# A change to a kernel

A Trainium2 kernel in raw Bass. Each change is traced through the code before it is run; then its result is given, and at the end why.

## The inputs

From the reference program:

~~~python
kernel_name = 'mk_adj_resnorm_d2_adj_r2_2f5a1f'
_drawn_inputs = setup_inputs
def setup_inputs(seed: int=0):
    np.random.seed(seed)
    _w = jnp.asarray
    def _rec_inputs():
        import jax
        import jax.numpy as jnp
        _gk = jax.random.key(seed)
        x = -9.806e-05 + 1 * jax.random.normal(jax.random.fold_in(_gk, 1), (4096, 64), jnp.float32)
        _a = jax.random.bernoulli(jax.random.fold_in(_gk, 2), 0.000488281, (4096, 4096))
        _a = jnp.logical_or(_a, jnp.swapaxes(_a, -1, -2))
        _a = jnp.logical_or(_a, jnp.eye(4096, dtype=bool))
        adj = _a.astype(jnp.int32)
        return (x, adj)
    x, adj = _rec_inputs()
    def _L0_gnn_setup():
        import jax, jax.numpy as jnp
        import numpy as np
        N = 4096
        D = 64
        NEG_INF = -9000000000000000.0
        LEAKY_SLOPE = 0.01
        key = jax.random.key(seed)
        k1, k2, k3 = jax.random.split(key, 3)
        h = jax.random.normal(k1, (N, D), dtype=jnp.float32)
        adj = jax.random.randint(k2, (N, N), 0, 2, dtype=jnp.int32)
        bound = float(np.sqrt(6.0 / (2 * D + 1)))
        a = jax.random.uniform(k3, (2 * D, 1), dtype=jnp.float32, minval=-bound, maxval=bound)
        return {'h': h, 'adj': adj, 'a': a}
    _L0_gnn_all = _L0_gnn_setup()
    _L0_gnn_in = {k: v for k, v in _L0_gnn_all.items() if k in ('a',)}
    del _L0_gnn_all
    def _L1_gnn_setup():
        import jax, jax.numpy as jnp
        import numpy as np
        ALPHA = 0.2
        NEG_INF = -9000000000000000.0
        key = jax.random.key(seed)
        k1, k2, k3, k4 = jax.random.split(key, 4)
        N, F_IN, F_OUT = (512, 64, 64)
        h = jax.random.normal(k1, (N, F_IN), dtype=jnp.float32)
        adj = jax.random.randint(k2, (N, N), 0, 2, dtype=jnp.int32)
        lim_W = 1.414 * np.sqrt(6.0 / (F_IN + F_OUT))
        W = jax.random.uniform(k3, (F_IN, F_OUT), minval=-lim_W, maxval=lim_W, dtype=jnp.float32)
        lim_a = 1.414 * np.sqrt(6.0 / (2 * F_OUT + 1))
        a = jax.random.uniform(k4, (2 * F_OUT, 1), minval=-lim_a, maxval=lim_a, dtype=jnp.float32)
        return {'h': h, 'adj': adj, 'W': W, 'a': a}
    _L1_gnn_all = _L1_gnn_setup()
    _L1_gnn_in = {k: v for k, v in _L1_gnn_all.items() if k in ('W', 'a')}
    del _L1_gnn_all
    return {'x': x, 'adj': adj, 'L0_gnn_a': _L0_gnn_in['a'], 'L1_gnn_W': _L1_gnn_in['W'], 'L1_gnn_a': _L1_gnn_in['a']}
def setup_inputs(seed=0):
    import zlib
    import numpy as np
    out = dict(_drawn_inputs(seed))
    spreads = {}
    factors = {}
    for name, (base, spread) in spreads.items():
        noise = np.random.default_rng([zlib.crc32(name.encode()), seed]).standard_normal(out[name].shape)
        drawn = base * np.exp(spread * noise) if base else spread * noise
        out[name] = jnp.asarray(drawn.astype(out[name].dtype))
    for name, factor in factors.items():
        out[name] = (out[name] * factor).astype(out[name].dtype)
    return out
~~~

## The kernel

This version passes the check below. Parts that the changes do not touch are left out, as marked.

~~~python
from contextlib import ExitStack
import concourse.bass as bass
from concourse import mybir
P = 128
N = 4096
F = 64
NQ = 8
TI = 4
KB = 8
NB = 4
ROWS = TI * P
KP = 2
NU = KB // KP
UW = KP * P
LEAD = 2
FD = F + 1
PD = F + 2
SPLIT = 3
WC = SPLIT * FD
SR = 4
MR = 2
SLOPE = (0.01, 0.2)
EPS = 1e-5
BELOW, ABOVE = -40.0, 20.0
LEAST = 1e-30
WORD = 0xFFFFFFFF
NOT_BINARY = 0xC7C7C7C7
EPI = (13, 17)
EARLY = 5
STAGED = 2
LOOKS = (3, 4, 5, 6)
LATE_LOOKS = {2: (2, 4, 6), NQ - 1: (1,)}
LATE = 13
WEIGH = 2
XP = 4
MEAN_STEPS = (1, 2, 4, 5)
ALU = mybir.AluOpType
ACT = mybir.ActivationFunctionType
AX = mybir.AxisListType
F32 = mybir.dt.float32
BF16 = mybir.dt.bfloat16
FP8 = mybir.dt.float8e4
I32 = mybir.dt.int32
U32 = mybir.dt.uint32
U16 = mybir.dt.uint16
U8 = mybir.dt.uint8
I8 = mybir.dt.int8
def fast_attention(nc, x, adj, a0, w1, a1, x1_dram, out, flag, stored):
    with ExitStack() as ctx:
        def sb(name, shape, dt):
            return ctx.enter_context(nc.sbuf_tensor(name, shape, dt))
        def ps(name, shape, dt):
            return ctx.enter_context(nc.psum_tensor(name, shape, dt))
        def sem(name):
            return ctx.enter_context(nc.semaphore(name))
# ... lines 56 to 59 left out
        pos = sb("pos", [P, MR, ROWS, NB], I8)
        wmov = sb("wmov", [P, KB * NB, 2 * WC], BF16)
        vsum = sb("vsum", [P, 2, F], F32)
        val = sb("val", [P, KB * NB, FD], F32)
# ... lines 64 to 91 left out
        def spare(q, half):
            flat = mask_t[:, q, :, :, :].rearrange("p k t i -> p (k t i)").bitcast(F32)
            return flat[:, half * NQ * TI * F:(half + 1) * NQ * TI * F].rearrange("p (t d) -> p t d", d=F)
# ... lines 95 to 129 left out
        rows_turned = sem("rows_turned")
        xt_set = sem("xt_set")
        projected = sem("projected")
        grp_set = sem("grp_set")
        scur_set = sem("scur_set")
        spread = sem("spread")
        stat_set = sem("stat_set")
        stat_turned = sem("stat_turned")
        gst_set = sem("gst_set")
        max_spread = sem("max_spread")
        cmax_set = sem("cmax_set")
        dcen_set = sem("dcen_set")
        b_set = sem("b_set")
        scen_set = sem("scen_set")
        a_set = sem("a_set")
        w_prod = [sem(f"w_prod{i}") for i in range(2)]
        w_vec = sem("w_vec")
        w_act = sem("w_act")
        limits = sem("limits")
        ok_set = sem("ok_set")
        ok_turned = sem("ok_turned")
        flag_set = sem("flag_set")
        val_summed = sem("val_summed")
        mean_ps = sem("mean_ps")
        mean_set = sem("mean_set")
        signs = sem("signs")
        negs = sem("negs")
        poss = sem("poss")
        mm_done = sem("mm_done")
        acc_ready = sem("acc_ready")
        acc_free = sem("acc_free")
        pdone = [sem(f"pdone{i}") for i in range(2)]
        recips = sem("recips")
        bn_part = sem("bn_part")
        bn_done = sem("bn_done")
        elu_exp = sem("elu_exp")
        tile_summed = sem("tile_summed")
# ... lines 167 to 188 left out
        def staged(g):
            c0 = first_staged + g * NB * 2 * WC
            return staged_words[:, c0:c0 + NB * 2 * WC]
        def steps_of(g):
            c0 = first_staged + g * NB * 2 * WC
            return range(c0 // (2 * TI * P), (c0 + NB * 2 * WC - 1) // (2 * TI * P) + 1)
        def is_staged(layer, g):
            return layer == 1 and g < STAGED
        def parts_of(layer, g):
            if g % 2 == 0:
                return split[:, :, :, :, :]
            return staged_split if is_staged(layer, g) else other_split[layer]
        def weights_of(layer, g):
            if is_staged(layer, g):
                return staged(g).rearrange("p (b c) -> p b c", b=NB)
            return wmov[:, NB * g:NB * g + NB]
        def top_of(layer, g):
            return parts_of(layer, g).rearrange("p b s r c -> p (b s r c)").bitcast(BF16)\
                .rearrange("p (b s r c h) -> p b s r c h", b=NB, s=2, r=2, h=2)[:, :, :, :, :, 1]
# ... lines 208 to 218 left out
        def wide(col, c):
            return col.unsqueeze(2).broadcast_to([P, TI, c])
        def later(count):
            return not isinstance(count, int) or count > 0
        def apart(eng, count):
            if not isinstance(count, int):
                eng.nop(nofuse=True)
        def is_first(q):
            return isinstance(q, int) and q == 0
        def is_second(q):
            return isinstance(q, int) and q == 1
        def is_last_but_one(q):
            return isinstance(q, int) and q == NQ - 2
        def is_last(q):
            return isinstance(q, int) and q == NQ - 1
        def all_supertiles(eng, body):
            for layer in range(2):
                body(layer, 0)
                body(layer, 1)
                with eng.Fori(0, (NQ - 4) // 2) as i:
                    body(layer, 2 * i + 2)
                    body(layer, 2 * i + 3)
                body(layer, NQ - 2)
                body(layer, NQ - 1)
        def s_lots(layer, q):
            return 6 if layer else 2 if q < 2 else 4
        def ahead(layer, q, k, steps):
            if layer == 1 or is_last(q) and k + steps >= KB:
                return None
            return q + (k + steps) // KB, (k + steps) % KB
        def before(layer, q):
            if is_first(q):
                return None if layer == 0 else (0, NQ - 1, NQ - 1)
            return layer, q - 1, NQ * layer + q - 1
        def multiply(eng, ops, layer, g):
            n = NQ * layer + g
            cs = slice(NB * g, NB * g + NB)
            if layer == 1:
                eng.wait_ge(grp_set, 3 * (g + 1))
                eng.wait_ge(b_set, 4 if g < EARLY else 2 * (g - EARLY) + 6)
                if g % 2 and not is_staged(1, g):
                    eng.wait_ge(turned, KB * (NQ - 1) + 6)
            elif g:
                eng.wait_ge(poss, max(g - 1, 1))
            if n > 1:
                eng.wait_ge(w_vec, WEIGH * (n - 1))
                eng.wait_ge(w_act, n - 1)
            ops.tensor_tensor(parts_of(layer, g)[:, :, :, 0, :], val[:, cs, :].unsqueeze(2).broadcast_to([P, NB, 2, FD]),
                              bcol[:, :, cs].rearrange("p s b -> p b s").unsqueeze(3).broadcast_to([P, NB, 2, FD]),
                              ALU.mult).then_inc(w_prod[g % 2], 1)
        def epilogue_sums(eng, ops, layer, q, Q):
            done, base = pdone[layer], EPI[layer] * q
            numf, tmpf = num[:, :, 0:F], tmp[:, :, 0:F]
            eng.wait_ge(acc_free, TI * (Q + 1))
            eng.wait_ge(a_set, s_lots(layer, q))
            ops.tensor_tensor(num, part[:, :, 0, :], wide(acol[:, layer, 0, q, :], FD), ALU.mult)\
                .then_inc(done, 1)
            ops.tensor_tensor(tmp, part[:, :, 1, :], wide(acol[:, layer, 1, q, :], FD), ALU.mult)\
                .then_inc(done, 1)
            eng.wait_ge(done, base + 2)
            ops.tensor_tensor(num, num, tmp, ALU.add).then_inc(done, 1)
# ... lines 280 to 316 left out
        def epilogue_norm(eng, ops, layer, q, Q):
            done, end = pdone[layer], EPI[layer] * (q + 1)
            numf = num[:, :, 0:F]
            eng.wait_ge(bn_done, TI * (Q + 1))
            apart(eng, q)
            ops.tensor_scalar(var, mv[:, :, 1], EPS, None, ALU.add).then_inc(done, 1)
            eng.wait_ge(done, end - 3)
            if ops is nc.gpsimd:
                ops.tensor_tensor(rstd, var, mhalf, ALU.pow).then_inc(done, 1)
            ops.tensor_tensor(numf, numf, wide(mv[:, :, 0], F), ALU.subtract).then_inc(done, 1)
        def epilogue_end(eng, ops, layer, q, Q):
            done, end = pdone[layer], EPI[layer] * (q + 1)
            numf = num[:, :, 0:F]
            eng.wait_ge(done, end - 1)
            if later(Q):
                eng.wait_ge(stored, 16 * Q)
            if layer == 1:
                eng.wait_ge(rows_turned, NQ)
            elif later(q):
                eng.wait_ge(rows_turned, q)
            ops.tensor_tensor(xout[:, :, :], numf, wide(rstd, F), ALU.mult).then_inc(done, 1)
        block = ctx.enter_context(nc.Block())
        @block.sync
        def _(sp):
# ... lines 341 to 346 left out
            def store(layer, q):
                sp.wait_ge(pdone[layer], EPI[layer] * (q + 1))
                sp.dma_start((x1_v if layer == 0 else out_v)[q], xout[:, :, :].rearrange("p t d -> p (t d)"))\
                    .then_inc(stored, 16)
            def load_resid(q):
                if later(q):
                    sp.wait_ge(pdone[1], EPI[1] * q - 4)
                sp.wait_ge(stored, 16 * NQ)
                sp.dma_start(resid[:, :, :].rearrange("p t d -> p (t d)"), x1_v[q]).then_inc(res_landed, 16)
            def move_weights(g):
                sp.wait_ge(w_vec, WEIGH * (NQ + g + 1))
                sp.wait_ge(w_act, NQ + g + 1)
                sp.wait_ge(mm_done, KB * (NQ - 1) + g + 1)
                sp.dma_start(wmov[:, NB * g:NB * g + NB].rearrange("p b c -> p (b c)"), staged(g)).then_inc(moved[g], 16)
            def body(layer, q):
                if layer == 0 and is_last(q):
                    for g in range(STAGED):
                        move_weights(g)
                if before(layer, q) is not None:
                    store(*before(layer, q)[0:2])
                if layer == 1:
                    load_resid(q)
            all_supertiles(sp, body)
            sp.wait_ge(out_end, 1)
            sp.dma_start(out_v[NQ - 1], xout[:, :, :].rearrange("p t d -> p (t d)")).then_inc(stored, 16)
        @block.gpsimd
        def _(pool):
# ... lines 374 to 379 left out
            nc.gpsimd.affine_select(out=ident[:, :], in_=ident[:, :], compare_op=ALU.not_equal, fill=1.0,
                                    base=0, pattern=[[-1, P]], channel_multiplier=1).then_inc(ident_set, 1)
            nc.gpsimd.memset(val[:, :, F:FD], 1.0).then_inc(ones_col, 1)
            nc.gpsimd.memset(proj[:, :, :], 0.0).then_inc(proj_zero, 1)
            pool.wait_ge(ones_set, 3)
            def load_adj(q, u):
                if later(q):
                    pool.wait_ge(turned, KB * (q - 1) + KP * (u + 1))
                nc.gpsimd.dma_start(enc8[:, u, :, :], adj_v[q, u]).then_inc(adj_landed[u], 16)
# ... lines 389 to 412 left out
            def body(layer, q):
                done = before(layer, q)
                stages = {0: epilogue_sums, 1: epilogue_empty_rows, 2: epilogue_divide, 4: epilogue_norm,
                          5: epilogue_end}
                loads = {0: (0,), 2: (1,), 4: (2,), 6: (3,)} if layer == 0 and not (is_first(q) or is_last(q)) else {}
                groups = {}
                if layer == 0 and is_last_but_one(q):
                    groups = {3: (0,), 5: (1,)}
                if layer == 0 and is_last(q):
                    groups = {3: (2,), 5: (3, 4, 5)}
                for k in range(KB):
                    for u in loads.get(k, ()):
                        load_adj(q + 1, u)
                    if done is not None and k in stages:
                        stages[k](pool, nc.gpsimd, *done)
                    for g in groups.get(k, ()):
                        multiply(pool, nc.gpsimd, 1, g)
                    if layer == 0 and k == 3 and q >= 2:
                        add_values(q - 2)
            def change_layers():
                add_values(NQ - 2)
                multiply(pool, nc.gpsimd, 1, 6)
                pool.wait_ge(pdone[0], EPI[0] * NQ - 3)
                nc.gpsimd.tensor_tensor(rstd, var, mhalf, ALU.pow).then_inc(pdone[0], 1)
                multiply(pool, nc.gpsimd, 1, 7)
                add_values(NQ - 1)
            def add_values(g):
                pool.wait_ge(grp_set, 3 * g + 1)
                v = val[:, NB * g:NB * g + NB, 0:F]
                if g == 0:
                    nc.gpsimd.tensor_tensor(vsum[:, :, :], v[:, 0:2], v[:, 2:4], ALU.add).then_inc(val_summed, 1)
                else:
                    for h in range(2):
                        pool.wait_ge(val_summed, 2 * g - 1 + h)
                        nc.gpsimd.tensor_tensor(vsum[:, :, :], vsum[:, :, :], v[:, 2 * h:2 * h + 2], ALU.add)\
                            .then_inc(val_summed, 1)
            for layer in range(2):
                for q in range(NQ):
                    if layer == 1 and is_first(q):
                        change_layers()
                    else:
                        body(layer, q)
            pool.wait_ge(mean_set, 2)
            pool.wait_ge(lone_set, 1)
# ... lines 457 to 462 left out
        def _(act):
# ... lines 464 to 474 left out
            def exps_of_d(layer, c0, c1, n):
                act.wait_ge(dcen_set, n + 1)
                nc.scalar.activation(bcol[:, 0, c0:c1], dcen[:, c0:c1], ACT.Exp).then_inc(b_set, 1)
                nc.scalar.activation(bcol[:, 1, c0:c1], dcen[:, c0:c1], ACT.Exp, scale=SLOPE[layer])\
                    .then_inc(b_set, 1)
            def exps_of_s(layer, q0, q1):
                act.wait_ge(scen_set, s_lots(layer, q0))
                for side, scale in ((0, 1 - SLOPE[layer]), (1, SLOPE[layer] - 1)):
                    nc.scalar.activation(acol[:, layer, side, q0:q1, :].rearrange("p q t -> p (q t)"),
                                         scen[:, side, TI * q0:TI * q1], ACT.Exp, scale=scale).then_inc(a_set, 1)
            def keep_parts(layer, g):
                n = NQ * layer + g
                w = weights_of(layer, g).rearrange("p b (s c) -> p b s c", s=2)[:, :, :, 0:2 * FD]
                if layer == 1 and not is_staged(1, g):
                    act.wait_ge(mm_done, KB * (NQ - 1) + g + 1)
                act.wait_ge(w_vec, WEIGH * n + 1)
                nc.scalar.copy(w, top_of(layer, g).rearrange("p b s r c -> p b s (r c)")).then_inc(w_act, 1)
            def copy_turned(g):
                act.wait_ge(rows_turned, g + 1)
                if later(g):
                    act.wait_ge(projected, g)
                apart(act, g)
                nc.scalar.copy(xt[:, :, :], pg[:, 0:TI * F].rearrange("p (h i) -> p h i", i=P)).then_inc(xt_set, 1)
            def group_values(g):
                act.wait_ge(projected, g + 1)
                apart(act, g)
                v = pg[:, 0:TI * PD].rearrange("p (b c) -> p b c", c=PD)
                vv = val[:, :, :].rearrange("p (g b) c -> p g b c", b=NB)
                dd = dcol[:, 1, :].rearrange("p (g b) -> p g b", b=NB)
                nc.scalar.copy(vv[:, g, :, 0:F], v[:, :, 0:F]).then_inc(grp_set, 1)
                nc.scalar.copy(dd[:, g, :], v[:, :, F]).then_inc(grp_set, 1)
                nc.scalar.copy(scol[:, 1, g, :], v[:, :, F + 1]).then_inc(grp_set, 1)
            def elu(q):
                act.wait_ge(pdone[1], EPI[1] * q + 9)
                nc.scalar.activation(tmp[:, :, 0:F], tmp[:, :, 0:F], ACT.Exp).then_inc(elu_exp, 1)
            def compare(layer, q, k):
                Q = NQ * layer + q
# ... lines 512 to 526 left out
            def body(layer, q):
                done = before(layer, q)
                for k in range(KB):
# ... lines 530 to 533 left out
                    compare(layer, q, k)
                    if layer == 0 and is_first(q):
                        if k == 0:
                            exps_of_d(0, 0, KB * NB, 0)
                        else:
                            keep_parts(0, k - 1)
                        if k == KB - 1:
                            keep_parts(0, k)
                        if k == 6:
                            exps_of_s(0, 0, 2)
                    if layer == 0 and is_second(q) and k == KB - 1:
                        exps_of_s(0, 2, NQ)
                    if layer == 0 and is_last_but_one(q):
                        if k == 3:
                            exps_of_d(1, 0, NB * EARLY, 1)
                        if k == 6:
                            keep_parts(1, 0)
                    if layer == 0 and is_last(q):
                        if k == 4:
                            exps_of_d(1, NB * EARLY, NB * (EARLY + 1), 2)
                        if k == 6:
                            keep_parts(1, 2)
                    if layer == 1 and is_first(q):
                        if k == 0:
                            group_values(NQ - 2)
                        if k == 2:
                            exps_of_d(1, NB * (NQ - 2), NB * (NQ - 1), 3)
                        if k in (0, 1, 6, 7):
                            keep_parts(1, {0: 4, 1: 5, 6: 6, 7: 7}[k])
                    if layer == 1 and is_second(q) and k == 1:
                        exps_of_s(1, 0, NQ)
                    if layer == 0 and done is not None and k == 0 and not is_second(q):
                        group_values(q - 2)
                    if layer == 0 and done is not None and k == KB - 1:
                        copy_turned(done[1])
                        if is_last(q) or is_last_but_one(q):
                            keep_parts(1, 3 if is_last(q) else 1)
                    if done is not None and done[0] == 1 and k == 5:
                        elu(done[1])
            all_supertiles(act, body)
            act.wait_ge(pdone[1], EPI[1] * (NQ - 1))
            for t in range(TI - 1):
                act.wait_ge(tile_summed, t + 1)
                nc.scalar.activation(num[:, t, :], part[:, t, 0, :], ACT.Copy, scale=acol[:, 1, 0, NQ - 1, t:t + 1])\
                    .then_inc(side_scaled, 1)
            act.wait_ge(low_end, 1)
            nc.scalar.activation(tmp[:, :, 0:F], tmp[:, :, 0:F], ACT.Exp).then_inc(elu_exp, 1)
        @block.vector
        def _(dve):
            def look(n):
                dve.wait_ge(masked, KP * (n + 1))
                dve.wait_ge(looked, n + 1)
                nc.vector.scalar_tensor_tensor(odd[:, :], mask_pairs[:, n, :], NOT_BINARY, odd[:, :],
                                               ALU.bitwise_and, ALU.bitwise_or).then_inc(looked, 1)
            def extract(q, k):
                dve.wait_ge(turned, KB * q + k + 1)
                if is_last(q):
                    if k == 0:
                        dve.wait_ge(w_act, NQ + STAGED)
                    for g in range(STAGED):
                        if k == steps_of(g)[0]:
                            dve.wait_ge(moved[g], 16)
                apart(dve, q)
                nc.vector.tensor_scalar(mask_t[:, q, k, :, :], tb[:, :, :].bitcast(U32), WORD, None,
                                        ALU.bitwise_and).then_inc(masked, 1)
            def over_rows(a, tiles):
                return a.unsqueeze(1).broadcast_to([P, tiles, F])
            def find_max(layer, chunks):
                nc.vector.tensor_reduce(stat[:, 0:1], dcol[:, layer, 0:chunks], AX.X, ALU.max).then_inc(stat_set, 1)
            def spread_max(layer):
                dve.wait_ge(stat_turned, layer + 1)
                nc.vector.tensor_reduce(gst[0:1, 0:1], pg[0:1, 0:P], AX.X, ALU.max).then_inc(gst_set, 1)
            def centre(layer, c0, c1):
                dve.wait_ge(cmax_set, layer + 1)
                nc.vector.tensor_scalar(dcen[:, c0:c1], dcol[:, layer, c0:c1], cmax[:, layer, 0:1], ABOVE,
                                        ALU.subtract, ALU.min).then_inc(dcen_set, 1)
            def take_max(layer):
                dve.wait_ge(max_spread, layer + 1)
                nc.vector.tensor_copy(cmax[:, layer, 0:1], pg[:, P:P + 1]).then_inc(cmax_set, 1)
            def clip_s(layer, q0, q1):
                flat, cs = scol[:, layer, q0:q1, :].rearrange("p q t -> p (q t)"), slice(TI * q0, TI * q1)
                nc.vector.tensor_scalar(scen[:, 0, cs], flat, cmax[:, layer, 0:1], 0.0, ALU.add, ALU.min)\
                    .then_inc(scen_set, 1)
                nc.vector.tensor_scalar(scen[:, 1, cs], flat, cmax[:, layer, 0:1], 0.0, ALU.add, ALU.max)\
                    .then_inc(scen_set, 1)
            def sum_s(q0, q1, sums):
                dve.wait_ge(s_next, 1)
                dve.wait_ge(s_first, 2 if q1 == NQ else 1)
                nc.vector.tensor_reduce(scol[:, 0, q0:q1, :].rearrange("p q t -> p (q t)"), s_prod[:, TI * q0:TI * q1],
                                        AX.X, ALU.add).then_inc(s_set, 1)
                dve.wait_ge(s_set, sums)
            def set_scur(Q, layer, q):
                if later(Q):
                    dve.wait_ge(spread, Q)
                nc.vector.tensor_copy(scur[:, :], scol[:, layer, q, :]).then_inc(scur_set, 1)
            def weigh(layer, g):
# ... lines 630 to 634 left out
                nc.vector.tensor_tensor(rest, both[:, :, :, 0, :], top[:, :, :, 0, :], ALU.subtract)\
                    .then_inc(w_vec, 1)
                if layer == 1 and not is_staged(1, g):
                    dve.wait_ge(mm_done, KB * (NQ - 1) + g + 1)
                dve.wait_ge(w_vec, WEIGH * n + 1)
                nc.vector.tensor_tensor(w[:, :, :, 2, :], rest, top[:, :, :, 1, :], ALU.subtract)\
                    .then_inc(w_vec, 1)
            def negative(layer, q, k):
                u = KB * (NQ * layer + q) + k
                bits = mask_t[:, q, k, :, :].rearrange("p t i -> p (t i)").bitcast(U16)
                dve.wait_ge(signs, u + 1)
                if layer == 0:
                    dve.wait_ge(masked, u + 1)
                nc.vector.tensor_tensor(neg16[:, k % SR, :], neg16[:, k % SR, :], bits, ALU.bitwise_and)\
                    .then_inc(negs, 1)
            def positive(layer, q, k):
                u = KB * (NQ * layer + q) + k
                bits = mask_t[:, q, k, :, :].rearrange("p t i -> p (t i)").bitcast(U16)
                if later(u - MR + 1):
                    dve.wait_ge(mm_done, u - MR + 1)
                dve.wait_ge(negs, u + 1)
                nc.vector.tensor_tensor(pos16[:, k % MR, :], neg16[:, k % SR, :], bits, ALU.bitwise_xor)\
                    .then_inc(poss, 1)
# ... lines 658 to 671 left out
            def take_reciprocal(layer, q):
                dve.wait_ge(pdone[layer], EPI[layer] * q + 5)
                nc.vector.reciprocal(rden, den).then_inc(recips, 1)
            def take_stats(layer, q, Q):
                dve.wait_ge(pdone[layer], EPI[layer] * (q + 1) - 4)
                for t in range(TI):
                    nc.vector.bn_stats(bst[:, t, :], num[:, t, 0:F]).then_inc(bn_part, 1)
                dve.wait_ge(bn_part, TI * (Q + 1))
                apart(dve, q)
                for t in range(TI):
                    nc.vector.bn_aggr(mv[:, t, :], bst[:, t, :]).then_inc(bn_done, 1)
            def find_limits(layer):
                dve.wait_ge(dcen_set, 5 if layer else 1)
                for i, op in enumerate((ALU.min, ALU.max)):
                    nc.vector.tensor_reduce(lim[:, i, layer:layer + 1], dcen[:, :], AX.X, op).then_inc(limits, 1)
            def judge():
                dve.wait_ge(looked, NU * NQ + 1)
                nc.vector.tensor_reduce(strange[:, :], odd[:, :], AX.X, ALU.max).then_inc(limits, 1)
                dve.wait_ge(limits, 5)
                nc.vector.tensor_scalar(lim[:, 0, :], lim[:, 0, :], BELOW, None, ALU.is_ge).then_inc(limits, 1)
                nc.vector.tensor_scalar(lim[:, 1, :], lim[:, 1, :], ABOVE, None, ALU.is_lt).then_inc(limits, 1)
                nc.vector.tensor_scalar(strange[:, :], strange[:, :], 0.0, None, ALU.is_le).then_inc(limits, 1)
                dve.wait_ge(limits, 8)
                nc.vector.tensor_reduce(ok[:, 0:1], lim[:, :, :].rearrange("p a b -> p (a b)"), AX.X, ALU.min)\
                    .then_inc(ok_set, 1)
                dve.wait_ge(ok_set, 1)
                nc.vector.tensor_tensor(ok[:, 0:1], ok[:, 0:1], strange[:, :], ALU.min).then_inc(ok_set, 1)
            def set_flag():
                dve.wait_ge(ok_turned, 1)
                nc.vector.tensor_reduce(ok[0:1, 1:2], pg[0:1, P:2 * P], AX.X, ALU.min).then_inc(ok_set, 1)
                dve.wait_ge(ok_set, 3)
                nc.vector.tensor_scalar(flag[0:1, 0:1], ok[0:1, 1:2], 0.5, None, ALU.is_lt).then_inc(flag_set, 1)
            def take_mean(layer):
                dve.wait_ge(mean_ps, layer + 1)
                shares = pg[:, :] if layer == 0 else pg[:, 0:2 * F]
                nc.vector.tensor_reduce(meanv[:, :], shares.rearrange("p (c f) -> p f c", f=F), AX.X, ALU.add)\
                    .then_inc(mean_set, 1)
            def times(c0, c1, which, out):
                return nc.vector.tensor_tensor(out[:, c0:c1], x_chunks[:, c0:c1], over_rows(att0[:, which, :], c1 - c0),
                                               ALU.mult)
            dve.wait_ge(a_landed, 16)
            def sum_d(h):
                dve.wait_ge(d_mult, h + 1)
                cs = slice(h * piece, (h + 1) * piece)
                nc.vector.tensor_reduce(dcol[:, 0, cs], d_prod[:, cs], AX.X, ALU.add).then_inc(d_set, 1)
# ... lines 717 to 769 left out
            def body(layer, q):
                if layer == 1 and is_first(q):
                    change_layers()
                    return
                Q = NQ * layer + q
                done = before(layer, q)
                for k in range(KB):
                    if done is not None and done[0] == 1:
                        if k == 3:
                            take_reciprocal(*done[0:2])
                        if k == 7:
                            take_stats(*done)
                    negative(layer, q, k)
                    positive(layer, q, k)
                    if ahead(layer, q, k, 1):
                        extract(*ahead(layer, q, k, 1))
                    if done is not None and k == 0:
                        sum_parts(*done)
                    if layer == 0 and is_first(q) and k < KB - 1:
                        weigh(0, k + 1)
                    if done is not None and done[0] == 0:
                        if k == 2:
                            take_reciprocal(*done[0:2])
                        if k == 3:
                            take_stats(*done)
                    if layer == 0 and not (is_first(q) or is_second(q) or is_last_but_one(q) or is_last(q)):
                        if k in LOOKS:
                            look(4 * q - 8 + LOOKS.index(k))
                    if layer == 1 and not (is_first(q) or is_second(q)):
                        steps = LATE_LOOKS[NQ - 1 if is_last(q) else 2]
                        if k in steps:
                            look(3 * q + (LATE - 3 + steps.index(k)))
                        if is_last(q) and k == 3:
                            judge()
                        if is_last(q) and k == KB - 1:
                            set_flag()
                    if layer == 1 and is_second(q) and k == 1:
                        take_mean(1)
                    if layer == 1 and is_second(q) and k == 3:
                        find_limits(1)
                    if layer == 0 and is_first(q):
                        if k == 1:
                            sum_s(1, 2, 2)
                        if k == 4:
                            clip_s(0, 0, 2)
                    if layer == 0 and is_second(q):
                        if k == 0:
                            take_mean(0)
                        if k == 2:
                            dve.wait_ge(val_set, 2)
# ... lines 820 to 828 left out
                    if k == 2:
                        if not is_last(q):
                            set_scur(Q + 1, layer, q + 1)
                        elif layer == 0:
# ... lines 833 to 849 left out
            def finish():
# ... lines 851 to 854 left out
                def sum_tile(t):
                    if t < TI - 1:
                        dve.wait_ge(acc_ready, (TI - 1) * Q + t + 1)
                    else:
                        dve.wait_ge(mm_done, KB * (Q + 1))
                    nc.vector.tensor_reduce(
                        part[:, t, :, :],
                        acc[t][:, 0:2 * WC].rearrange("p (s r c) -> p s c r", s=2, r=SPLIT),
                        AX.X, ALU.add).then_inc(tile_summed, 1)
                def add_sides(t):
                    dve.wait_ge(side_scaled, t + 1)
                    nc.vector.scalar_tensor_tensor(num[:, t, :], part[:, t, 1, :], acol[:, 1, 1, q, t:t + 1],
                                                   num[:, t, :], ALU.mult, ALU.add).then_inc(tile_added, 1)
# ... lines 868 to 903 left out
                dve.wait_ge(rstd_end, 1)
                dve.wait_ge(stored, 16 * (2 * NQ - 1))
                nc.vector.tensor_tensor(xout[:, :, :], numf, wide(rstd, F), ALU.mult).then_inc(out_end, 1)
            all_supertiles(dve, body)
            finish()
        @block.tensor
        def _(pe):
            def turn_masks(q, k):
                n = KB * q + k
                if is_first(q) and k == 0:
                    pe.wait_ge(adj_first, 16)
                else:
                    pe.wait_ge(adj_landed[k // KP], 16 * (q + 1))
                if later(n):
                    pe.wait_ge(masked, n)
                for t in range(TI):
                    ins = nc.tensor.transpose(tb[:, t, :], enc[:, k // KP, t, k % KP * P:(k % KP + 1) * P], ident[:, :])
                ins.then_inc(turned, 1)
            def spread_rows(Q, bank):
                pe.wait_ge(scur_set, Q + 1)
                if later(Q - 1):
                    pe.wait_ge(signs, KB * (Q - 1))
                for t in range(TI):
                    ins = nc.tensor.transpose(srcb[:, bank, t * P:(t + 1) * P], scur[:, t:t + 1].broadcast_to([P, P]),
                                              ident[:, :])
                ins.then_inc(spread, 1)
            def turn_stat(layer):
                pe.wait_ge(stat_set, layer + 1)
                nc.tensor.transpose(pg[0:1, 0:P], stat[:, 0:1], ident[:, :]).then_inc(stat_turned, 1)
            def spread_stat(layer):
                pe.wait_ge(gst_set, layer + 1)
                nc.tensor.matmul(pg[:, P:P + 1], ones[0:1, 0:1].broadcast_to([1, P]), gst[0:1, 0:1], start=True, stop=True)\
                    .then_inc(max_spread, 1)
            def turn_group(g):
                pe.wait_ge(pdone[0], EPI[0] * (g + 1))
                if later(g):
                    pe.wait_ge(grp_set, 3 * g)
                else:
                    pe.wait_ge(mean_set, 1)
                if is_last(g):
                    pe.wait_ge(cmax_set, 2)
                apart(pe, g)
                for h in range(TI // 2):
                    ins = nc.tensor.transpose(pg[:, h * P:(h + 1) * P],
                                              xout[:, 2 * h:2 * h + 2, :].rearrange("p t d -> p (t d)"), ident[:, :])
                ins.then_inc(rows_turned, 1)
            def project_group(g):
                pe.wait_ge(xt_set, g + 1)
                for h in range(TI // 2):
                    ins = nc.tensor.matmul(pg[:, 2 * h * PD:2 * (h + 1) * PD], xt[:, h, :],
                                           proj[:, :, :].rearrange("p t c -> p (t c)"), start=True, stop=True)
                ins.then_inc(projected, 1)
            def products(layer, q, k, between):
                Q = NQ * layer + q
                u = KB * Q + k
                pe.wait_ge(poss, u + 1)
                apart(pe, q)
                if layer == 1 and is_first(q) and k < STAGED:
                    pe.wait_ge(moved[k], 16)
                elif is_first(q):
                    pe.wait_ge(w_vec, WEIGH * (NQ * layer + k + 1))
                    pe.wait_ge(w_act, NQ * layer + k + 1)
                for t in range(TI):
                    if t == TI // 2:
                        between()
                    if k == 0 and later(Q):
                        pe.wait_ge(acc_free, TI * (Q - 1) + t + 1)
                        apart(pe, q)
                    for b in range(NB):
                        c = NB * k + b
                        for side, m in enumerate((pos8[:, k % MR], neg8[:, k % SR])):
                            first = k == 0 and b == 0 and side == 0
                            last = k == KB - 1 and b == NB - 1 and side == 1
                            ins = nc.tensor.matmul(
                                acc[t][:, side * WC:(side + 1) * WC], m[:, t * P:(t + 1) * P, b],
                                wmov[:, c, side * WC:(side + 1) * WC], start=first, stop=last, skip_group_check=True)
                    if k == KB - 1 and t < TI - 1:
                        ins.then_inc(acc_ready, 1)
                ins.then_inc(mm_done, 1)
            def one_tile(t, k):
                for b in range(NB):
                    c = NB * k + b
                    for side, m in enumerate((pos8[:, k % MR], neg8[:, k % SR])):
                        last = k == KB - 1 and b == NB - 1 and side == 1
                        ins = nc.tensor.matmul(
                            acc[t][:, side * WC:(side + 1) * WC], m[:, t * P:(t + 1) * P, b],
                            wmov[:, c, side * WC:(side + 1) * WC], start=False, stop=last, skip_group_check=True)
                return ins
            def last_two_steps():
                u = KB * (2 * NQ - 1) + KB - 2
                pe.wait_ge(poss, u + 1)
                for t in range(TI // 2):
                    one_tile(t, KB - 2)
                pe.wait_ge(poss, u + 2)
                for t in range(TI // 2):
                    one_tile(t, KB - 1).then_inc(acc_ready, 1)
                one_tile(2, KB - 2)
                one_tile(2, KB - 1).then_inc(acc_ready, 1)
                one_tile(3, KB - 2).then_inc(mm_done, 1)
                one_tile(3, KB - 1).then_inc(mm_done, 1)
            def mean_pass(i):
                if i == 0:
                    for h in range(XP):
                        pe.wait_ge(x_landed[h], 16)
                    pe.wait_ge(cmax_set, 1)
                last = i == len(MEAN_STEPS) - 1
                ins = nc.tensor.matmul(pg[:, :], share[:, :].broadcast_to([P, P]), x_chunks[:, i * KB:(i + 1) * KB],
                                       start=i == 0, stop=last)
                if last:
                    ins.then_inc(mean_ps, 1)
# ... lines 1014 to 1026 left out
            def body(layer, q):
                Q = NQ * layer + q
                done = before(layer, q)
                for k in range(KB):
                    def between():
                        if ahead(layer, q, k, LEAD):
                            turn_masks(*ahead(layer, q, k, LEAD))
                        if layer == 0 and is_first(q) and k in MEAN_STEPS:
                            mean_pass(MEAN_STEPS.index(k))
                        if layer == 1 and is_second(q) and k == 0:
                            pe.wait_ge(val_summed, 2 * NQ - 1)
                            nc.tensor.matmul(pg[:, 0:2 * F], share[:, :].broadcast_to([P, P]), vsum[:, :, :],
                                             start=True, stop=True).then_inc(mean_ps, 1)
                        if layer == 0 and done is not None:
                            if k == 5:
                                turn_group(done[1])
                            if k == 6:
                                project_group(done[1])
                        if layer == 1 and is_first(q) and k == 4:
                            turn_group(NQ - 1)
# ... lines 1047 to 1066 left out
def general_attention(nc, x, adj, a0, w1, a1, out):
    R = N // P
    G = R // TI
    NV = 10
    ROW_STEPS = (4, 8)
    with ExitStack() as ctx:
        def sb(name, shape, dt):
            return ctx.enter_context(nc.sbuf_tensor(name, shape, dt))
        def sem(name):
            return ctx.enter_context(nc.semaphore(name))
# ... lines 1077 to 1102 left out
        spread_ps = ctx.enter_context(nc.psum_tensor("g_spread_ps", [P, TI, P], F32))
        turn_ps = ctx.enter_context(nc.psum_tensor("g_turn_ps", [P, 2, TI, P], F32))
        sum_ps = ctx.enter_context(nc.psum_tensor("g_sum_ps", [P, F], F32))
        xct_ps = ctx.enter_context(nc.psum_tensor("g_xct_ps", [F, P], F32))
        h_ps = ctx.enter_context(nc.psum_tensor("g_h_ps", [P, F], F32))
# ... lines 1108 to 1120 left out
        steps = sem("g_steps")
# ... lines 1122 to 1131 left out
        stored = sem("g_stored")
        def values(layer):
            return hg[:, :, :] if layer else xg[:, 0]
        def apart(eng, count):
            if not isinstance(count, int):
                eng.nop(nofuse=True)
        block = ctx.enter_context(nc.Block())
        @block.sync
        def _(sp):
# ... lines 1141 to 1145 left out
            for layer in range(2):
                def row_tile(r):
                    n = R * layer + r
                    if not isinstance(n, int) or n > 0:
                        sp.wait_ge(tile_done, n)
                    sp.dma_start(adj_t[:, :], adj.rearrange("(t p) j -> t p j", p=P)[r]).then_inc(adj_landed, 16)
                    if layer == 1:
                        sp.wait_ge(tile_done, n + 1)
                        sp.dma_start(out.rearrange("(t p) d -> t p d", p=P)[r], o[:, :]).then_inc(stored, 16)
                row_tile(0)
                with sp.Fori(1, R) as r:
                    row_tile(r)
            sp.wait_ge(stored, 16 * R)
        @block.gpsimd
        def _(pool):
            nc.gpsimd.memset(ident[:, :], 0.0).then_inc(ident_zero, 1)
            nc.gpsimd.memset(mhalf[:, :], -0.5).then_inc(constants, 1)
            pool.wait_ge(ident_zero, 1)
            nc.gpsimd.affine_select(out=ident[:, :], in_=ident[:, :], compare_op=ALU.not_equal, fill=1.0,
                                    base=0, pattern=[[-1, P]], channel_multiplier=1).then_inc(constants, 1)
            pool.wait_ge(constants, 2)
            with pool.Fori(0, 2 * R) as n:
                pool.wait_ge(var_set, n + 1)
                nc.gpsimd.tensor_tensor(rstd[:, :], var[:, :], mhalf[:, :], ALU.pow).then_inc(rstd_set, 1)
        @block.scalar
        def _(act):
            for layer in range(2):
                with act.Fori(0, R) as r:
                    n = R * layer + r
                    act.wait_ge(steps, NV * n + NV)
                    act.nop(nofuse=True)
                    nc.scalar.activation(e[:, :], e[:, :], ACT.Exp, bias=nmax[:, :]).then_inc(exps, 1)
                    if layer == 1:
                        act.wait_ge(rows_done[1], ROW_STEPS[1] * r + 2)
                        nc.scalar.activation(low[:, :], low[:, :], ACT.Exp).then_inc(low_exp, 1)
# ... lines 1181 to 1207 left out
                    def turn(g):
                        if g >= 2:
                            pe.wait_ge(w_copied, G * n + g - 1)
                            pe.nop(nofuse=True)
                        for t in range(TI):
                            c = TI * g + t
                            ins = nc.tensor.transpose(turn_ps[:, g % 2, t, :], e[:, c * P:(c + 1) * P], ident[:, :])
                        ins.then_inc(w_turned, 1)
# ... lines 1216 to 1227 left out
        def _(dve):
            dve.wait_ge(landed, 16 * 4)
            for layer in range(2):
# ... lines 1231 to 1251 left out
                def row_tile(r):
                    n = R * layer + r
                    base = NV * n
                    nc.vector.tensor_copy(s_cur[:, :], s_col[:, r, :]).then_inc(steps, 1)
                    dve.wait_ge(steps, base + 1)
                    apart(dve, r)
                    nc.vector.tensor_scalar(e[:, :], d_row[:, :], s_cur[:, 0:1], None, ALU.add).then_inc(steps, 1)
                    dve.wait_ge(steps, base + 2)
                    apart(dve, r)
                    nc.vector.tensor_scalar(slope[:, :], e[:, :], SLOPE[layer], None, ALU.mult).then_inc(steps, 1)
                    dve.wait_ge(steps, base + 3)
                    nc.vector.tensor_tensor(e[:, :], e[:, :], slope[:, :], ALU.max).then_inc(steps, 1)
                    dve.wait_ge(adj_landed, 16 * (n + 1))
                    apart(dve, r)
                    nc.vector.tensor_scalar(edge[:, :], adj_t[:, :], 0.0, None, ALU.is_gt).then_inc(steps, 1)
                    dve.wait_ge(steps, base + 5)
                    nc.vector.tensor_tensor(e[:, :], e[:, :], edge[:, :], ALU.mult).then_inc(steps, 1)
                    nc.vector.tensor_scalar(slope[:, :], edge[:, :], -1.0, 9e15, ALU.add, ALU.mult).then_inc(steps, 1)
                    dve.wait_ge(steps, base + 7)
                    nc.vector.tensor_tensor(e[:, :], e[:, :], slope[:, :], ALU.add).then_inc(steps, 1)
                    dve.wait_ge(steps, base + 8)
                    nc.vector.tensor_reduce(nmax[:, :], e[:, :], AX.X, ALU.max).then_inc(steps, 1)
                    dve.wait_ge(steps, base + 9)
                    apart(dve, r)
                    nc.vector.tensor_scalar(nmax[:, :], nmax[:, :], -1.0, None, ALU.mult).then_inc(steps, 1)
                    dve.wait_ge(exps, n + 1)
                    nc.vector.tensor_reduce(total[:, :], e[:, :], AX.X, ALU.add).then_inc(total_set, 1)
# ... lines 1279 to 1291 left out
                    if layer == 1 and not (isinstance(r, int) and r == 0):
                        dve.wait_ge(stored, 16 * r)
                        apart(dve, r)
                    nc.vector.tensor_scalar(o[:, :], sum_ps[:, :], total[:, 0:1], None, ALU.mult).then_inc(done, 1)
# ... lines 1296 to 1311 left out
                    dve.wait_ge(done, row + ROW_STEPS[layer] - 1)
                    apart(dve, r)
                    nc.vector.bn_aggr(mv[:, :], bst[:, :]).then_inc(done, 1)
                    dve.wait_ge(done, row + ROW_STEPS[layer])
                    apart(dve, r)
                    nc.vector.tensor_scalar(var[:, :], mv[:, 1:2], EPS, None, ALU.add).then_inc(var_set, 1)
                    dve.wait_ge(rstd_set, n + 1)
                    apart(dve, r)
                    nc.vector.tensor_scalar(o[:, :] if layer else xg[:, 1, r, :], o[:, :], mv[:, 0:1], rstd[:, 0:1],
                                            ALU.subtract, ALU.mult).then_inc(tile_done, 1)
                row_tile(0)
                with dve.Fori(1, R) as r:
                    row_tile(r)
                dve.wait_ge(tile_done, R * (layer + 1))
def program(nc, x, adj, a0, w1, a1, x1_dram, out):
    with nc.sbuf_tensor("spread_flag", [1, 1], I32) as flag, nc.semaphore("stored") as stored:
        fast_attention(nc, x, adj, a0, w1, a1, x1_dram, out, flag, stored)
        too_far = nc.values_load(flag[0:1, 0:1], min_val=0, max_val=1)
        with nc.If(too_far > 0):
            nc.sync.wait_ge(stored, 16 * 2 * NQ)
            nc.gpsimd.wait_ge(stored, 16 * 2 * NQ)
            general_attention(nc, x, adj, a0, w1, a1, out)
        nc.sync.wait_ge(stored, 16 * 2 * NQ)
def kernel(x, adj, L0_gnn_a, L1_gnn_W, L1_gnn_a):
    import numpy as _np
    import concourse.bacc as _bacc
    from concourse import mybir as _mybir
    from concourse.bass_utils import run_bass_kernel_spmd as _run
    nc = _bacc.Bacc("TRN2", target_bir_lowering=False, num_devices=1)
    arrays, args = {}, []
    for name, a in (("x", x), ("adj", adj), ("a0", L0_gnn_a), ("w1", L1_gnn_W), ("a1", L1_gnn_a)):
        a = _np.ascontiguousarray(a)
        arrays[f"in_{name}"] = a
        args.append(nc.dram_tensor(f"in_{name}", a.shape, _mybir.dt.from_np(a.dtype), kind="ExternalInput").ap())
    args.append(nc.dram_tensor("x1_rows", (N, F), F32, kind="Internal").ap())
    args.append(nc.dram_tensor("out_0", (N, F), F32, kind="ExternalOutput").ap())
    program(nc, *args)
    r = _run(nc, [arrays], core_ids=[0])
    return r.results[0]["out_0"]
~~~

## The check

Each version is built for the chip and then run in the instruction-level simulator with its race detector on. The run must end, and the outputs must be finite and agree with the reference within bounds. A version can fail by a data race, a semaphore race, a deadlock, NaN or inf, wrong values, a read of memory that it has not written, or a refusal by the build. The simulator fills memory that was never written with NaN and refuses most reads of bytes that still belong to an earlier tile.

## Change 1, to the kernel above

~~~diff
--- before.py
+++ after.py
@@ -28,9 +28,9 @@
 EPI = (13, 17)
 EARLY = 5
 STAGED = 2
-LOOKS = (3, 4, 5, 6)
-LATE_LOOKS = {2: (2, 4, 6), NQ - 1: (1,)}
-LATE = 13
+LOOKS = (4, 5, 6)
+LATE_LOOKS = (2, 4, 5, 6)
+LATE = 12
 WEIGH = 2
 XP = 4
 MEAN_STEPS = (1, 2, 4, 5)
@@ -145,6 +145,7 @@
         w_prod = [sem(f"w_prod{i}") for i in range(2)]
         w_vec = sem("w_vec")
         w_act = sem("w_act")
+        w_pool = sem("w_pool")
         limits = sem("limits")
         ok_set = sem("ok_set")
         ok_turned = sem("ok_turned")
@@ -435,6 +436,9 @@
                 pool.wait_ge(pdone[0], EPI[0] * NQ - 3)
                 nc.gpsimd.tensor_tensor(rstd, var, mhalf, ALU.pow).then_inc(pdone[0], 1)
                 multiply(pool, nc.gpsimd, 1, 7)
+                w = wmov[:, NB * 7:NB * 8].rearrange("p b (s c) -> p b s c", s=2)[:, :, :, 0:2 * FD]
+                pool.wait_ge(w_vec, WEIGH * (NQ + 7) + 1)
+                nc.gpsimd.tensor_copy(w, top_of(1, 7).rearrange("p b s r c -> p b s (r c)")).then_inc(w_pool, 1)
                 add_values(NQ - 1)
             def add_values(g):
                 pool.wait_ge(grp_set, 3 * g + 1)
@@ -558,8 +562,8 @@
                             group_values(NQ - 2)
                         if k == 2:
                             exps_of_d(1, NB * (NQ - 2), NB * (NQ - 1), 3)
-                        if k in (0, 1, 6, 7):
-                            keep_parts(1, {0: 4, 1: 5, 6: 6, 7: 7}[k])
+                        if k in (0, 1, 6):
+                            keep_parts(1, {0: 4, 1: 5, 6: 6}[k])
                     if layer == 1 and is_second(q) and k == 1:
                         exps_of_s(1, 0, NQ)
                     if layer == 0 and done is not None and k == 0 and not is_second(q):
@@ -794,11 +798,10 @@
                             take_stats(*done)
                     if layer == 0 and not (is_first(q) or is_second(q) or is_last_but_one(q) or is_last(q)):
                         if k in LOOKS:
-                            look(4 * q - 8 + LOOKS.index(k))
-                    if layer == 1 and not (is_first(q) or is_second(q)):
-                        steps = LATE_LOOKS[NQ - 1 if is_last(q) else 2]
-                        if k in steps:
-                            look(3 * q + (LATE - 3 + steps.index(k)))
+                            look(3 * q - 6 + LOOKS.index(k))
+                    if layer == 1 and not is_first(q):
+                        if k in LATE_LOOKS and not (is_second(q) or is_last(q)):
+                            look(4 * q - 8 + (LATE + LATE_LOOKS.index(k)))
                         if is_last(q) and k == 3:
                             judge()
                         if is_last(q) and k == KB - 1:
@@ -962,7 +965,10 @@
                     pe.wait_ge(moved[k], 16)
                 elif is_first(q):
                     pe.wait_ge(w_vec, WEIGH * (NQ * layer + k + 1))
-                    pe.wait_ge(w_act, NQ * layer + k + 1)
+                    if layer == 1 and k == KB - 1:
+                        pe.wait_ge(w_pool, 1)
+                    else:
+                        pe.wait_ge(w_act, NQ * layer + k + 1)
                 for t in range(TI):
                     if t == TI // 2:
                         between()
@@ -1327,11 +1333,10 @@
     with nc.sbuf_tensor("spread_flag", [1, 1], I32) as flag, nc.semaphore("stored") as stored:
         fast_attention(nc, x, adj, a0, w1, a1, x1_dram, out, flag, stored)
         too_far = nc.values_load(flag[0:1, 0:1], min_val=0, max_val=1)
+        nc.sync.wait_ge(stored, 16 * 2 * NQ)
         with nc.If(too_far > 0):
-            nc.sync.wait_ge(stored, 16 * 2 * NQ)
             nc.gpsimd.wait_ge(stored, 16 * 2 * NQ)
             general_attention(nc, x, adj, a0, w1, a1, out)
-        nc.sync.wait_ge(stored, 16 * 2 * NQ)
 def kernel(x, adj, L0_gnn_a, L1_gnn_W, L1_gnn_a):
     import numpy as _np
     import concourse.bacc as _bacc
~~~

### Trace

1. The hunks, in order.
- Constants: `LOOKS` drops from four to three entries, `LATE_LOOKS` becomes a tuple of four, `LATE` goes from 13 to 12.
- New semaphore `w_pool`.
- Pool `change_layers`: after `multiply(pool, nc.gpsimd, 1, 7)` come a wait on `w_vec` and a `tensor_copy` into `wmov[:, 28:32]`, incrementing `w_pool`.
- Scalar body: `keep_parts(1, 7)` at k = 7 is removed.
- Vector body: the indices and places of `look` change.
- Tensor `products`: layer 1, first supertile, k = 7 waits on `w_pool` instead of `w_act`.
- `program`: the sync wait on `stored` moves ahead of the `If`, and the one after it goes.

2. Do the looks still cover every n from 0 to 31? `mask_pairs` holds NU * NQ = 4 * 8 = 32 pairs. In layer 0 looks run for q = 2..5 with `3 * q - 6 + LOOKS.index(k)`: q = 2 gives 0, 1, 2; q = 3 gives 3..5; q = 5 gives 9..11. In layer 1 they run for q = 2..6 with `4 * q - 8 + (LATE + ...)`: q = 2 gives 12..15, q = 4 gives 20..23, q = 6 gives 28..31. That is 12 + 20 = 32, in rising order with no gap.

`look(n)` waits `looked >= n + 1` and adds one, so the count begins at 1, as it did before (the old 16 + 15 + 1 looks also made 32). `judge` waits `NU * NQ + 1` = 33, and it runs in q = 7 at k = 3, after look 31 in q = 6 at k = 6. The count is met.

3. Are the mask pairs present and intact when looked at? `look(n)` waits `masked >= 2(n + 1)`. Look 0 at q = 2, k = 4 needs 2, and look 11 at q = 5, k = 6 needs 24; over 40 steps have been issued on the same queue by then. Layer 1 starts with all 64 extracted.

Could mask memory have been given away in layer 1? At layer 1, q, the looks fall on masks of supertile q + 1 (12..15 is supertile 3 at q = 2). `negative` and `positive` still have to read those masks afterwards. Supertiles 0 to 2 are looked at in layer 0. Staged weights share words with late masks, but they are moved out before the steps of `extract(7, ...)` that write those words, the first of which waits on `moved[g]`.

4. Do the Python conditions hold with a loop variable? `is_second` and `is_last` return False for a symbolic q, so bodies 2..5 look. Concrete q = 6 looks, while 1 and 7 do not. The layer 1, q = 0 body returns early. `LATE_LOOKS` is no longer indexed as a dict in any printed line, so the name is consistent.

5. The pool copy: are shapes and operands legal? `wmov[:, 28:32]` viewed as `p b s c` with c = 195, cut to 0:130, is [128, 4, 2, 130] bf16. `top_of(1, 7)` is [p, 4, 2, 2, 65] with steps of two bf16 elements. In `r c h`, r steps 130 and c steps 2, so r and c merge uniformly to 130. The removed `keep_parts(1, 7)` used the same views. Both operands are in SBUF: the source was written by pool's own `multiply`, and `wmov` is declared with `sb`. The offset of 2 bytes is aligned for bf16. `tensor_copy` is among GPSIMD's operations.

6. Is the source complete? The copy reads products (r = 0) and rests (r = 1). It waits `w_vec >= 2 * 15 + 1` = 31, the increment of `rest` in `weigh(1, 7)`, the first of that call's two. One engine alone increments `w_vec`, in order, so 31 means exactly that. The beginning of `weigh` is left out, but `rest` is a subtraction from pool's product. The value matches the former scalar wait.

7. Suspicion: `keep_parts(1, 7)` also waited `mm_done >= KB * (NQ - 1) + 8` = 64, since layer 0's last step (q = 7, k = 7) reads `wmov[:, 28:32]`. The pool copy has no such wait. Does `w_vec >= 31` supply it? The previous `weigh(1, 6)` waited only for 63, and the wait for 64 stands after the `rest` increment, so not by these lines alone.

Other waits precede on pool's queue. `multiply(1, 7)` waits `grp_set >= 24`. The last three increments come from `group_values(7)`, which waits `projected >= 8`, which comes from `project_group(7)`. That call waits `xt_set >= 8`, from `copy_turned(7)`, which waits `rows_turned >= 8`; `turn_group(7)` stands at layer 1, q = 0, k = 4. Those transposes are issued on the tensor queue after all layer 0 products. The Trainium skill, on TensorE, states that matmuls start and complete in program order, so the old readers are finished. Each link is a semaphore or the tensor queue. Pool also waits `pdone[0] >= 101`, which belongs to the epilogue of the last layer 0 supertile. The write follows the last old read.

8. Overlap with the vector engine: `weigh(1, 7)` then writes `w[:, :, :, 2, :]`, columns 130..194 of each side, while pool writes 0..129. The bytes are disjoint, and both only read `top`.

9. The readers of the new weights: `products(1, 0, 7)` waits `w_vec >= 32` and `w_pool >= 1`. Later supertiles follow on the same queue. Layer 0, k = 7 takes the `else` branch, `w_act >= 8`. Layer 1, k = 2..6 needs `w_act` 11..15, and scalar now reaches 8 + 7 = 15 with `keep_parts(1, 6)`. Other printed waits: `multiply(1, 7)` asks 14, `move_weights` at most 10, `extract` 10. Nothing printed asks for 16.

10. Can pool's new wait close a cycle? Pool blocks on `weigh(1, 7)`, which needs the already issued `multiply(1, 7)`. The order inside the vector `change_layers` is left out. Held back behind the wait on pool is `add_values(7)`, whose `val_summed` 15 is asked for by the tensor engine in layer 1, q = 1, k = 0, then the epilogue of (1, 0) in the next body. Neither is needed for step 7's vector work: `positive(1, 0, 7)` needs `mm_done` 70, step k = 5. Tensor k = 7 waits on pool and vector only, so the chain runs one way.

11. Scalar loses the waits `mm_done` 64 and `w_vec` 31. Among its printed followers, `exps_of_s(1, 0, NQ)` and `elu` carry their own waits on `scen_set` and `pdone`, and the activations after `all_supertiles` wait on `pdone[1]`, `tile_summed` and `low_end`. `compare` is partly left out.

12. `program`: the stores number 15 from `store` plus the final one, 16 * 16 = 256 = `16 * 2 * NQ`. Sync meets this before the `If` on either branch, so `out` is complete when the branch is not taken. When taken, sync has waited earlier than before, pool still waits inside, and `general_attention` ends with its own `sp.wait_ge(stored, 16 * R)` on its own `g_stored`. The dropped trailing wait would have been already satisfied.

13. No fault survives. The riskiest new access is pool's write to `wmov[:, 28:32]` without an `mm_done` wait; it is closed by `eng.wait_ge(grp_set, 3 * (g + 1))` with g = 7, through the tensor queue's order. What remains uncertain is the left-out parts of `weigh`, `compare` and the vector `change_layers`. The forecast is that this version passes.

Verdict before the run: it passes the check (chance of passing: 88 in 100).

### Result

The version passed the check. It also gave the right result on a Trainium2 chip.

## Why change 1 passed

A near version deadlocked:

~~~text
DeadlockException: Deadlock detected!
simulate(): machine quiescent with 57 timeline(s) still parked — deadlock:
  core 0 I-1622: parked on SemWait { wait: SyncWait { sync_type: semaphore, id: 173, ant_name: Some("tile_summed"), wait_mode: sem_ge_imm, wait_value: Some(1), wait_reg: None }, receive_overhead_ns: 8 }
  core 0 I-167: parked on SemWait { wait: SyncWait { sync_type: semaphore, id: 182, ant_name: Some("out_end"), wait_mode: sem_ge_imm, wait_value: Some(1), wait_reg: None }, receive_overhead_ns: 0 }
[cut]
~~~

From that version to this one:

~~~diff
--- before.py
+++ after.py
@@ -800,6 +800,6 @@
                         if k in LOOKS:
                             look(3 * q - 6 + LOOKS.index(k))
-                    if layer == 1 and not (is_first(q) or is_second(q) or is_last(q)):
-                        if k in LATE_LOOKS:
+                    if layer == 1 and not is_first(q):
+                        if k in LATE_LOOKS and not (is_second(q) or is_last(q)):
                             look(4 * q - 8 + (LATE + LATE_LOOKS.index(k)))
                         if is_last(q) and k == 3:
~~~

The place easiest to break is the guard round `judge()` and `set_flag()`, which this change rewrites. Both sit under `is_last(q)`, so the enclosing test must admit layer 1, q = 7. Here it is `if layer == 1 and not is_first(q):`, and the exclusion of second and last stands on the inner line, `if k in LATE_LOOKS and not (is_second(q) or is_last(q)):`. Looks stop at q = 6 after n = 31, `looked` can reach 33, and `judge` meets `NU * NQ + 1`.

In the near version the outer test held `or is_last(q)`, so neither call was ever emitted, and with them went every printed increment of `ok_set` and `flag_set`. Its run parks I-1622 on `tile_summed` at 1, which is the scalar engine's `act.wait_ge(tile_summed, t + 1)`, and I-167 on `out_end` at 1, the last wait in the sync block of `fast_attention`. Both follow on `finish()`. Likely the tensor engine stopped on a wait for `ok_set` before the last products; such a wait would be among the lines left out, and the message as cut does not name it. The passing kernel before the change used an outer test without `is_last`.

The rule is from the code: a semaphore with no emitted increment leaves its waiter parked, if it waits for 1 or more.

The trace in hindsight. Steps 2 and 4 decided it: 12 + 20 looks reach n = 31, and `judge` "runs in q = 7 at k = 3". They do not set out the nesting of the outer and inner guards, which is what the near version broke.

Step 7 holds by the printed helper bodies and the count 24, but the call sites of `group_values(7)`, `project_group(7)` and `copy_turned(7)` are left out. Step 10 rested on the unseen vector `change_layers`; the run settles that its new pool wait closes no cycle in the simulator. Step 3 left unsettled who uses `spare`. The chip run also gave the right result.

To carry over. When a guard over periodic work is narrowed, list the other calls nested under it and check that the iteration each one tests for still enters, above all those whose semaphores other engines wait on.
